# A change to a kernel

A Trainium2 kernel in raw Bass. Each change is traced through the code before it is run; then its result is given, and at the end why.

## The inputs

From the reference program:

~~~python
kernel_name = 'mk_flamingo_gated_d2_seqx_r8_b286d2'
~~~

The reference program's inputs, by name, type and shape:

~~~text
x: float32 [4, 256, 128]
ctx_512: float32 [4, 512, 64]
g_xattn: float32 [2]
g_ffn: float32 [2]
L0_xattn_Wk: float32 [128, 128]
L0_xattn_bk: float32 [128]
L0_xattn_Wq: float32 [128, 128]
L0_xattn_bq: float32 [128]
L0_xattn_Wv: float32 [128, 128]
L0_xattn_bv: float32 [128]
L0_xattn_Wck: float32 [64, 128]
L0_xattn_bck: float32 [128]
L0_xattn_Wcq: float32 [128, 128]
L0_xattn_bcq: float32 [128]
L0_xattn_Wcv: float32 [64, 128]
L0_xattn_bcv: float32 [128]
L0_xattn_Wp: float32 [128, 128]
L0_xattn_bp: float32 [128]
L0_ffn_gate_w: float32 [8, 128]
L0_ffn_wi_gate: float32 [8, 512, 128]
L0_ffn_wi_up: float32 [8, 512, 128]
L0_ffn_wo: float32 [8, 128, 512]
L1_xattn_Wq: float32 [128, 128]
L1_xattn_bq: float32 [128]
L1_xattn_Wk: float32 [64, 128]
L1_xattn_bk: float32 [128]
L1_xattn_Wv: float32 [64, 128]
L1_xattn_bv: float32 [128]
L1_ffn_Wg: float32 [8, 128]
L1_ffn_bg: float32 [8]
L1_ffn_w1: float32 [8, 256, 128]
L1_ffn_w2: float32 [8, 128, 128]
~~~

## The kernel

This version passes the check below. Parts that the changes do not touch are left out, as marked.

~~~python
from contextlib import ExitStack
import concourse.bass as bass
from concourse import mybir
F32 = mybir.dt.float32
BF16 = mybir.dt.bfloat16
U32 = mybir.dt.uint32
ALU = mybir.AluOpType
ACT = mybir.ActivationFunctionType
AX = mybir.AxisListType
P = 128
BANK = 512
EPS = 1e-5
# ... lines 13 to 17 left out
def flamingo_gated_kernel(nc, a, out):
    B, S, D = a["x"].shape
    SC, DC = a["ctx_512"].shape[1:]
    H = 16
    HD = D // H
    SCALE = float(HD) ** -0.5
    NT = B * S // P
    QT = S // P
    NC = B * SC // P
    CT = SC // P
    TOK = B * S
    E = a["L0_ffn_gate_w"].shape[0]
# ... lines 30 to 41 left out
    QUAD = 4
# ... lines 43 to 47 left out
    with ctx:
        def sb(name, shape, dt=F32):
            return ctx.enter_context(nc.sbuf_tensor(name, shape, dt))
        def sem(name):
            return ctx.enter_context(nc.semaphore(name))
        x_sb = sb("x_sb", [P, NT, D])
# ... lines 54 to 74 left out
        tanh_g = sb("tanh_g", [P, 4])
# ... lines 76 to 92 left out
        h_t = sb("h_t", [P, TOK])
# ... lines 94 to 101 left out
        N_P_PARTS = P_BATCHES * 3 * XW // (2 * BANK)
        N_P_MORE = NPT - 2 * (2 * XW // BANK) - N_P_PARTS
        p_more = sb("p_more", [P, N_P_MORE * BANK])
        p_slots = [x.rearrange("p (s n) -> p s n", n=BANK)[:, i, :]
                   for x, m in ((qk[:, :, :].rearrange("p s n -> p (s n)"), 2 * XW // BANK),
                                (qk_r[:, :, :].rearrange("p s n -> p (s n)"), 2 * XW // BANK),
                                (p_more[:, :], N_P_MORE),
                                (parts[:, 0:P_BATCHES].rearrange("p b c n -> p (b c n)")[:, 0:N_P_PARTS * 2 * BANK]
                                 .bitcast(F32), N_P_PARTS)) for i in range(m)]
        ot_sb = sb("ot_sb", [P, BANK])
# ... lines 112 to 118 left out
        y_sb, y_t = h_sb, h_t
        x1_sb = sb("x1_sb", [P, NT, D])
        c_sb = x1_sb[:, :, :].rearrange("p t (u d) -> p (t u) d", d=DC)
# ... lines 122 to 127 left out
        w_top = sb("w_top", [P, 2, NT])
        pick = sb("pick", [P, 2, NT, E])
        pick_b = sb("pick_b", [P, 2, NT, E], BF16)
        comb = sb("comb", [P, NT, E])
# ... lines 132 to 167 left out
        hh1 = q_place(0, 2 * BANK).rearrange("p (s k) -> p s k", s=2)
# ... lines 169 to 174 left out
        sg = qk_r[:, :, SC:SC + BANK]
        acc = k_place(3, 0, NT * D).rearrange("p (t d) -> p t d", t=NT)
        v1 = q_place(AFTER_HH + 6 * D + NC * P, NC * D).rearrange("p (t d) -> p t d", t=NC)
        q1_t = qk[:, :, SC:SC + BANK]
        raw1 = raw1_f.rearrange("p (e m d) -> p e m d", e=E, m=3)
        w1_t = k_place(0, 0, E * 3 * P).rearrange("p (e m f) -> p e m f", e=E, m=3)
# ... lines 181 to 185 left out
        psum = ctx.enter_context(nc.psum_tensor("psum", [P, 8 * BANK], F32))
        def bank(i, n=1):
            return psum[:, i * BANK:(i + n) * BANK]
# ... lines 189 to 215 left out
        mrow_in = [sem(f"mrow_in{n}") for n in range(2 * B)]
        s2_full = sem("s2_full")
        p_in = sem("p_in")
        masked = sem("masked")
        pv_done = sem("pv_done")
        ot_in = sem("ot_in")
        o_full = sem("o_full")
        o_clear = sem("o_clear")
        y_tail = sem("y_tail")
        rec_in = sem("rec_in")
        y_in = sem("y_in")
        xb_in = sem("xb_in")
        yt_full = sem("yt_full")
        yt_in = sem("yt_in")
        gw_in = sem("gw_in")
# ... lines 231 to 237 stand in the diff
        lg_full = [sem(f"lg_full{i}") for i in range(2)]
        gap_in = [sem(f"gap_in{i}") for i in range(2)]
        e_gap_in = [sem(f"e_gap_in{i}") for i in range(2)]
        pick_in = sem("pick_in")
        zeroed = sem("zeroed")
        put_in = sem("put_in")
        back_in = sem("back_in")
        put_out = sem("put_out")
        xs_in = [sem(f"xs_in{e}") for e in range(E)]
        xt_full = sem("xt_full")
        xt_in = sem("xt_in")
        eo_out = [sem(f"eo_out{i}") for i in range(2)]
        got_in = [[sem(f"got_in{s}{k}") for k in range(2)] for s in range(2)]
        count_full = sem("count_full")
        raw_in = [sem(f"raw_in{e}") for e in range(E)]
# ... lines 253 to 255 left out
        gu_full = [sem(f"gu_full{i}") for i in range(2)]
        sg_in = [sem(f"sg_in{i}") for i in range(2)]
        hh_in = [sem(f"hh_in{i}") for i in range(2)]
        dn_full = [sem(f"dn_full{i}") for i in range(2)]
        dn_taken = [sem(f"dn_taken{i}") for i in range(2)]
# ... lines 261 to 270 left out
        stored = sem("stored")
# ... lines 272 to 276 left out
            def link(ins):
                count[0] += 1
                ins.then_inc(s, 1)
                eng.wait_ge(s, count[0])
# ... lines 281 to 298 left out
        NPART = 2 * B
# ... lines 300 to 316 left out
        turn_at = {u[1]: i for i, u in enumerate(pass1) if u[0] == "turn"}
        turn_at[NPART - 1] = len(pass1)
        split_after = {b: max(i for i, u in enumerate(pass1) if u[0] != "turn" and u[1] == b)
# ... lines 320 to 328 left out
        NHT = TOK // BANK
        TPH = BANK // P
# ... lines 331 to 344 left out
        DOWN_AFTER = 1
        KV1_BANK = [2, 3, 4, 5] * 2
        N_IN_LATE = 10
        N_IN_WCK, N_IN_WQ, N_IN_W = 2, 6, 7
        UNITS1 = [(s, e) for s in range(NHT) for e in range(E)]
        CHOOSE_AFTER, WEIGH_AFTER = 2, 3
        HALF_AFTER = 1
        DN_BANK = [6, 7, 1, 0]
        W_BANK = [4, 5]
        HT_BANK, Q1_BANK = [0, 7], [4, 6]
        W1_BANK = [0, 1, 0, 1, 0, 5, 6, 5]
        LAST_DOWN = [6, 7, 1]
        def down_bank(e, t):
            return bank(LAST_DOWN[t] if e == E - 1 else 6)
        WEIGH_AT = 12
# ... lines 360 to 365 stand in the diff
        def every(cat, b, r):
            return cat[r:P:GROUP, b]
        def lay_out_q(b):
            for r in range(NPROD):
                yield every(qcat, b, r), parts[:, b, Q_PART[r], 0:QW]
        def lay_out_k(b, first, end):
            for r in range(NPROD):
                yield every(kcat, b, r)[:, :, first:end], parts[:, b, K_PART[r], QW + first:QW + end]
        SPLIT_DVE = 2
        SPLIT_POOL = 1
        def wait_laid(eng, b):
            eng.wait_ge(cat_in[b], 16 * 2 * NPROD)
            if b == 0:
                eng.wait_ge(self_in, 16 * NPROD)
        NG = NHEAD // QUAD
        STEPS = 3 * QUAD // 2
        TURN_AT, TURN_TAIL = 4, 1
# ... lines 383 to 402 left out
        def _(sp):
            x_in, c_in = a["x"].rearrange("b (t p) d -> p (b t) d", p=P), a["ctx_512"].rearrange("b (t p) d -> p (b t) d", p=P)
            sp.dma_start(x_sb[:, 0:QT, :], x_in[:, 0:QT, :]).then_inc(in_x[0], 16)
            sp.dma_start(c_sb[:, 0:CT, :], c_in[:, 0:CT, :]).then_inc(in_ctx[0], 16)
            for w, name in ((w_q, "Wq"), (w_cq, "Wcq"), (w_k, "Wk")):
                sp.dma_start(w[:, :], a["L0_xattn_" + name]).then_inc(in_wq, 16)
            sp.dma_start(x_sb[:, QT:NT, :], x_in[:, QT:NT, :]).then_inc(in_x[1], 16)
            sp.dma_start(c_sb[:, CT:NC, :], c_in[:, CT:NC, :]).then_inc(in_ctx[1], 16)
            def pad(b):
                for r in (M_ROW, M_ROW + 1):
                    sp.dma_start(every(kcat, b, r), ones_b[:, :]).then_inc(pad_in[b], 16)
                    sp.dma_start(every(qcat, b, r), zeros[:, 0:QW // 2].bitcast(BF16)).then_inc(pad_in[b], 16)
            def lay_out_batch(b):
                sp.wait_ge(parts_in, b + 1)
                for q, k in zip(lay_out_q(b), lay_out_k(b, 0, KW)):
                    for dst, src in (q, k):
                        sp.dma_start(dst, src).then_inc(cat_in[b], 16)
            sp.wait_ge(zero_in, 2)
            pad(0)
            sp.wait_ge(early_in, 1)
            for dst, src in lay_out_k(0, S, KW):
                sp.dma_start(dst, src).then_inc(cat_in[0], 16)
            sp.wait_ge(early_in, 2)
            for dst, src in lay_out_q(0):
                sp.dma_start(dst, src).then_inc(cat_in[0], 16)
            sp.wait_ge(parts_in, 1)
            for dst, src in lay_out_k(0, 0, S):
                sp.dma_start(dst, src).then_inc(self_in, 16)
            count = [0]
            def load(dst, src):
                sp.dma_start(dst, src).then_inc(in_late, 16)
                count[0] += 1
            def load_late():
# ... lines 436 to 440 left out
                load(b1_row[:, :], a["L1_xattn_bq"].unsqueeze(0))
                for w, n in ((w1_k, "k"), (w1_v, "v")):
                    load(w[0:DC, :], a["L1_xattn_W" + n])
                    load(w[DC:DC + 1, :], a["L1_xattn_b" + n].unsqueeze(0))
                assert count[0] == N_IN_LATE, count[0]
            def load_experts(b):
                if b < 3:
                    sp.wait_ge(s2_full, 3 * H * (b + 1))
                for e in (2 * b, 2 * b + 1):
                    for m, w in enumerate(expert_weights(e)):
                        sp.dma_start(raw[e][:, m, :, :], w).then_inc(raw_in[e], 16)
# ... lines 452 to 455 left out
            for n in range(NPART):
                sp.wait_ge(s1_free, turn_at[n] + 1)
                for par in range(PAR):
# ... lines 459 to 461 left out
                    if n % 2 == 0 and par == 0:
                        sp.wait_ge(pad_in[n // 2], 16 * 4)
                    sp.dma_start(dst[:, PP * (n % 2):PP * (n % 2 + 1), :],
# ... lines 465 to 471 left out
                if n in (2, 3):
                    for rows, w in zero_rows[n - 2:n - 1]:
                        n_each = rows.shape[0] * rows.shape[1] // P // w
                        sp.dma_start(rows.rearrange("r d -> (r d)").rearrange("(p m w) -> p m w", p=P, w=w),
                                     zeros[:, 0:w].unsqueeze(1).to_broadcast([P, n_each, w])).then_inc(zeroed, 16)
# ... lines 477 to 479 left out
            sp.wait_ge(pv_done, NG)
            load_experts(3)
            sp.wait_ge(put_out, 16 * 2 * NT)
            for e in range(E):
                first = e * SLOTS
                sp.dma_start(xs[:, e, 0:2, :], rows_in[first:first + 2 * P, :].rearrange("(p t) d -> p t d", t=2))\
                    .then_inc(xs_in[e], 16)
                sp.dma_start(xs[0:ST_ROWS[2], e, 2, :], rows_in[first + 2 * P:first + SLOTS, :]).then_inc(xs_in[e], 16)
            w1 = a["L1_ffn_w1"].rearrange("e (m p) d -> m p e d", m=2)
            raw1_of = [w1[0], w1[1], a["L1_ffn_w2"].rearrange("e d f -> d e f")]
            sp.wait_ge(tr_full[0], 3 * E)
            for m in range(3):
                sp.dma_start(raw1[:, :, m, :], raw1_of[m]).then_inc(raw1_in, 16)
            for i in range(2):
                sp.wait_ge(eo_out[i], 16 * 3 * (E // 2))
            back = rows_back.rearrange("(k t p) d -> k p t d", k=2, p=P)
            for s in range(NHT):
                half = slice(s * TPH, (s + 1) * TPH)
# ... lines 498 to 507 stand in the diff
            made = [0]
            def const(ins):
                made[0] += 1
                ins.then_inc(consts, 1)
                pool.wait_ge(consts, made[0])
            link(pool.memset(ident[:, :], 0.0))
            const(pool.affine_select(out=ident[:, :], in_=ident[:, :], pattern=[[-1, P]], compare_op=ALU.not_equal,
                                     fill=1.0, base=0, channel_multiplier=1))
            const(pool.memset(half_neg[:, :], -0.5))
            const(pool.memset(c_t[DC:DC + 1, 0:SC], 1.0))
            pool.memset(ones_b[:, :], 1.0).then_inc(zero_in, 1)
            def rstd_group(i, first, end):
                tiles = slice(first, end)
                pool.wait_ge(stats_in[i], end)
                link(pool.tensor_scalar(ln_rstd[:, tiles], ln_mv[:, tiles, 1], EPS, None, ALU.add))
# ... lines 523 to 548 left out
            link(pool.tensor_scalar(rank_off[:, :], rank_off[:, :], CAPACITY - 0.5, float(TOK), ALU.is_ge, ALU.mult))
            const(pool.tensor_scalar(rank_off[:, :], rank_off[:, :], -1.0, None, ALU.add))
# ... lines 551 to 562 left out
            def normalise(n):
                pool.wait_ge(rec_in, n + 1)
                link(pool.tensor_tensor(o_n[:, n % 2].rearrange("p k h d -> p (k h) d"),
                                        o_sb[:, n % 2].rearrange("p k h d -> p (k h) d")[:, :, 0:HD],
                                        o_rec[:, n % 2].rearrange("p k h -> p (k h)").unsqueeze(2)
                                        .to_broadcast([P, 2 * QT * QUAD, HD]), ALU.mult))
                b, at = n // (H // QUAD), n % (H // QUAD) * QUAD * HD
                pool.tensor_tensor(y_sb[:, QT * b:QT * (b + 1), at:at + QUAD * HD],
                                   o_n[:, n % 2, 0:QT].rearrange("p t h d -> p t (h d)"),
                                   o_n[:, n % 2, QT:2 * QT].rearrange("p t h d -> p t (h d)"),
                                   ALU.add).then_inc(y_in, 1)
            def add_bias():
                pool.wait_ge(in_late, 16 * N_IN_LATE)
                pool.wait_ge(tanh_in, 1)
                link(pool.tensor_tensor(b_p[:, :], b_p[:, :], bp_v[:, :], ALU.add))
                link(pool.tensor_scalar(bp_g[:, :], b_p[:, :], tanh_g[:, 0:1], None, ALU.mult))
                pool.tensor_tensor(x1_sb[:, :, :], x_sb[:, :, :], bp_g[:, :].unsqueeze(1).to_broadcast([P, NT, D]),
                                   ALU.add).then_inc(xb_in, 1)
            def split_max(n):
                pool.wait_ge(s1_free, split_after[n] + 1)
                whole = nmax[:, n % 2].rearrange("p t r q k -> p (t r) (q k)")
                part = [nmax_p[:, n % 2, :, i, :] for i in range(3)]
                link(pool.tensor_copy(part[0], whole))
                link(pool.tensor_tensor(nmax_r[:, :, :], whole, part[0], ALU.subtract))
# ... lines 587 to 621 left out
            for e in range(E):
                pool.wait_ge(dn_taken[0], e + 1)
                for t in range(NST):
                    if e == E - 1 and t > 0:
                        pool.wait_ge(dn_taken[0], E + t)
# ... lines 627 to 634 left out
        def _(act):
# ... lines 636 to 641 left out
            act.dma_start(w_ck[DC:DC + 1, :], a["L0_xattn_bck"].unsqueeze(0)).then_inc(in_wck, 16)
            for c, name in ((B_Q, "bq"), (B_CQ, "bcq"), (B_K, "bk")):
                act.dma_start(b_rows[c:c + 1, :], a["L0_xattn_" + name].unsqueeze(0)).then_inc(in_wq, 16)
# ... lines 645 to 649 left out
            for j, (kind, i) in enumerate(jobs):
                if j == job_at("k", 0) + 1:
                    load(w_v[:, :], a["L0_xattn_Wv"])
                    load(bv_col[:, :], a["L0_xattn_bv"].unsqueeze(1))
                    load(w_cv[0:DC, :], a["L0_xattn_Wcv"])
                    load(w_cv[DC:DC + 1, :], a["L0_xattn_bcv"].unsqueeze(0))
# ... lines 656 to 671 left out
                if kind == "ct":
                    act.activation(c_t[0:DC, i * BANK:(i + 1) * BANK], src[0:DC, :], ACT.Copy).then_inc(job_act, 1)
                elif kind == "xt":
                    act.activation(h_t[:, i * S:(i + 1) * S], src[:, 0:S], ACT.Copy).then_inc(job_act, 1)
# ... lines 676 to 700 left out
            act.activation(tanh_g[:, :], gates[:, :], ACT.Tanh).then_inc(tanh_in, 1)
# ... lines 702 to 708 left out
            for i in range(N_P_PARTS):
                for n in range(i * 2 * BANK // (3 * XW), ((i + 1) * 2 * BANK - 1) // (3 * XW) + 1):
# ... lines 711 to 718 left out
            for u in range(3 * NHEAD):
                head, w = 2 * (u // 6) + u % 2, (S + P if u % 6 < 2 else BANK)
# ... lines 721 to 732 left out
            def take_ht(i):
                act.wait_ge(ht_full[i], 1)
                act.activation(h_t[:, 0:BANK], bank(0), ACT.Copy).then_inc(ht_act[i], 1)
# ... lines 736 to 744 left out
            def routed_experts():
                def take_down(e):
                    act.wait_ge(dn_full[0], e + 1)
                    if e >= 2:
                        act.wait_ge(eo_out[e % 2], 48 * (e // 2))
                    act.activation(eo[:, e % 2, 0:2], bank(6)[:, 0:2 * D].rearrange("p (t d) -> p t d", t=2), ACT.Copy)
                    for side in range(2):
                        ins = act.activation(eo[0:HALF, e % 2, 2, side * HALF:(side + 1) * HALF],
                                             bank(6)[side * HALF:(side + 1) * HALF, 2 * D:2 * D + HALF], ACT.Copy)
                    ins.then_inc(dn_taken[0], 1)
                for e in range(E):
                    for f in range(NF0):
                        i = NF0 * e + f
                        act.wait_ge(gu_full[0], i + 1)
                        if i >= 2:
                            act.wait_ge(hh_in[0], i - 1)
                        act.activation(sg[:, i % 2, 0:SLOTS], bank(2 + 2 * (i % 2))[:, 0:SLOTS],
                                       ACT.Silu).then_inc(sg_in[0], 1)
                        if f == DOWN_AFTER and e > 0:
                            take_down(e - 1)
                act.wait_ge(eo_out[(E - 1) % 2], 48 * ((E - 1) // 2))
                for t in range(NST - 1):
                    act.wait_ge(dn_full[0], E + t)
                    act.activation(eo[:, (E - 1) % 2, t], down_bank(E - 1, t)[:, t * D:(t + 1) * D],
                                   ACT.Copy).then_inc(dn_taken[0], 1)
                act.wait_ge(dn_full[0], E + 2)
                for side in range(2):
                    ins = act.activation(eo[0:HALF, (E - 1) % 2, 2, side * HALF:(side + 1) * HALF],
                                         down_bank(E - 1, 2)[side * HALF:(side + 1) * HALF, 2 * D:2 * D + HALF], ACT.Copy)
                ins.then_inc(dn_taken[0], 1)
# ... lines 775 to 787 stand in the diff
                take_weights(n // 3, n % 3)
            routed_experts()
            for j in range(2 * B):
                act.wait_ge(kv1_full, j + 1)
                src = bank(KV1_BANK[j])
                if j < B:
                    act.activation(k1_t[:, j * BANK:(j + 1) * BANK], src, ACT.Copy).then_inc(kv1_act, 1)
                else:
                    dst = v1[:, CT * (j - B):CT * (j - B + 1), :]
                    act.activation(dst, src.rearrange("p (t d) -> p t d", t=CT), ACT.Copy).then_inc(kv1_act, 1)
            act.activation(table[:, :], half_neg[:, 0:1], ACT.Exp)
            def take_weights1(e):
                act.wait_ge(tr_full[1], e + 1)
                act.activation(w1_t[:, e], bank(W1_BANK[e])[:, 0:3 * P].rearrange("p (m f) -> p m f", m=3),
                               ACT.Copy).then_inc(wt_in[1], 1)
            for e in range(E - 3):
                take_weights1(e)
            def take_rows(s):
                act.wait_ge(ht_full[2], s + 1)
                act.activation(h_t[:, s * BANK:(s + 1) * BANK], bank(HT_BANK[s]), ACT.Copy).then_inc(ht_act[2], 1)
# ... lines 808 to 828 left out
        def _(dve):
# ... lines 830 to 834 left out
            def halves(s):
                return range(s * TPH, (s + 1) * TPH)
# ... lines 837 to 843 left out
            def normalise(i, s, x):
                dve.wait_ge(rstd_in[i], s + 1)
                for t in range(*groups_of(i)[s]):
                    dve.tensor_scalar(h_sb[:, t, :], x[:, t, :], ln_mv[:, t, 0:1], ln_rstd[:, t:t + 1],
                                      ALU.subtract, ALU.mult).then_inc(h_in[i], 1)
            dve.memset(zeros[:, :], 0.0).then_inc(zero_in, 1)
            dve.wait_ge(in_x[0], 16)
            statistics(0, 0, x_sb)
            dve.wait_ge(in_wck, 16 * N_IN_WCK)
            permute(w_perm[0:DC + 1, 3, :], w_ck)
            normalise(0, 0, x_sb)
# ... lines 855 to 858 left out
            statistics(0, 1, x_sb)
            def split(b, first, end, last):
                cols = slice(first, end)
                link(dve.tensor_copy(parts[:, b, 0, cols], qk[:, b, cols]))
                ins = dve.tensor_tensor(qk_r[:, b, cols], qk[:, b, cols], parts[:, b, 0, cols], ALU.subtract)
# ... lines 864 to 868 left out
                link(dve.tensor_copy(parts[:, b, 1, cols], qk_r[:, b, cols]))
                ins = dve.tensor_tensor(parts[:, b, 2, cols], qk_r[:, b, cols], parts[:, b, 1, cols], ALU.subtract)
# ... lines 871 to 873 left out
            statistics(0, 2, x_sb)
            normalise(0, 1, x_sb)
            dve.wait_ge(job_act, taken_count(job_at("q", 0)))
            split(0, 0, QW, False)
            normalise(0, 2, x_sb)
# ... lines 879 to 884 left out
            def split_max(n):
                dve.wait_ge(s1_free, split_after[n] + 1)
                whole = nmax[:, n % 2].rearrange("p t r q k -> p (t r) (q k)")
                part = [nmax_p[:, n % 2, :, i, :] for i in range(3)]
                link(dve.tensor_copy(part[0], whole))
                link(dve.tensor_tensor(nmax_r[:, :, :], whole, part[0], ALU.subtract))
# ... lines 891 to 902 left out
            for n in range(TAIL):
                at = min(pass1_before(STEPS * (n + 2) + TURN_AT) + 1, split_after[NPART - 1])
                sums_after.setdefault(at, []).append(n)
            for i, u in enumerate(pass1):
# ... lines 907 to 929 left out
            def divide_last(n):
# ... lines 931 to 934 left out
                link(dve.tensor_tensor(o_n[:, n % 2], turned[:, :, :, 0:HD],
                                       o_rec[:, n % 2].unsqueeze(3).to_broadcast([P, 2 * QT, QUAD, HD]), ALU.mult))
                b, at = n // (H // QUAD), n % (H // QUAD) * QUAD * HD
                dve.tensor_tensor(y_sb[:, QT * b:QT * (b + 1), at:at + QUAD * HD],
                                  o_n[:, n % 2, 0:QT].rearrange("p t h d -> p t (h d)"),
                                  o_n[:, n % 2, QT:2 * QT].rearrange("p t h d -> p t (h d)"),
                                  ALU.add).then_inc(y_tail, 1)
            def take_rows_turned(dst, full, taken, pieces):
                for number, place, at, first, end in pieces:
                    dve.wait_ge(full, number)
                    dve.tensor_copy(dst[:, first * P:end * P], bank(place)[:, at:at + (end - first) * P]).then_inc(taken, 1)
            def add_projected(number, place, at, first, end):
                rows = x1_sb[:, first:end, :].rearrange("p t d -> p (t d)")
                dve.wait_ge(proj_full, number)
                dve.scalar_tensor_tensor(out=rows, in0=bank(place)[:, at:at + (end - first) * P], scalar=tanh_g[:, 0:1], in1=rows,
                                         op0=ALU.mult, op1=ALU.add).then_inc(x1_in, 1)
            def take_ht(i):
                dve.wait_ge(ht_full[i], 2)
                dve.tensor_copy(h_t[:, BANK:TOK], bank(1)).then_inc(ht_dve[i], 1)
            def choose(layer, group=0, first=0, end=NT):
                tiles, n = slice(first, end), end - first
# ... lines 956 to 959 left out
                else:
                    link(dve.tensor_tensor(lg[:, tiles, :], src, b_g[:, :].unsqueeze(1).to_broadcast([P, n, E]), ALU.add))
                for t in range(first, end):
                    ins = dve.max(top[:, t, :], lg[:, t, :])
                link(ins)
                dve.tensor_tensor(gap[:, tiles], top[:, tiles, 1], top[:, tiles, 0], ALU.subtract).then_inc(gap_in[layer], 1)
                for t in range(first, end):
                    ins = dve.max_index(top_i[:, t, :], top[:, t, :], lg[:, t, :])
                link(ins)
                link(dve.tensor_copy(top_f[:, :, tiles], top_i[:, tiles, 0:2].rearrange("p t k -> p k t")))
                link(dve.tensor_tensor(pick[:, :, tiles, :],
                                       iota_e[:, :].unsqueeze(1).unsqueeze(1).to_broadcast([P, 2, n, E]),
                                       top_f[:, :, tiles].unsqueeze(3).to_broadcast([P, 2, n, E]), ALU.is_equal))
                if layer == 0:
                    dve.tensor_copy(pick_b[:, :, tiles, :], pick[:, :, tiles, :]).then_inc(pick_in, 1)
            def weigh(layer):
                dve.wait_ge(e_gap_in[layer], 1)
                link(dve.tensor_scalar(w_top[:, 1, :], e_gap[:, :], 1.0, None, ALU.add))
# ... lines 978 to 987 stand in the diff
            def route(group, first, end):
                n = end - first
                def of(x):
                    return x[:, :, first:end]
                link(dve.scalar_tensor_tensor(out=of(slot_base), in0=of(top_f), scalar=float(SLOTS),
                                              in1=of(slot_base), op0=ALU.mult, op1=ALU.add))
                dve.wait_ge(count_full, group + 1)
                link(dve.tensor_tensor(chosen[:, :, first:end, :],
                                       bank(COUNT_BANK[group])[:, 0:2 * n * E].rearrange("p (k t e) -> p k t e", k=2, t=n),
                                       pick[:, :, first:end, :], ALU.mult))
                link(dve.tensor_reduce(of(cnt), chosen[:, :, first:end, :], AX.X, ALU.add))
                dve.tensor_scalar(of(valid), of(cnt), float(CAPACITY) + 0.5, None, ALU.is_le)
                link(dve.tensor_tensor(of(slot), of(slot_base), of(cnt), ALU.add))
                link(dve.scalar_tensor_tensor(out=of(put_f), in0=of(valid), scalar=-FAR, in1=of(slot),
                                              op0=ALU.mult, op1=ALU.add))
                link(dve.tensor_scalar(of(put_f), of(put_f), FAR, None, ALU.add))
                dve.tensor_copy(of(put_at), of(put_f)).then_inc(put_in, 1)
            def weigh_routed():
                weigh(0)
                link(dve.tensor_tensor(flat(w_top), flat(w_top), flat(valid), ALU.mult))
                link(dve.tensor_scalar(flat(w_top), flat(w_top), tanh_g[:, 2:3], None, ALU.mult))
            def ways_back():
                for e in range(E):
                    dve.wait_ge(xs_in[e], 16 * 2)
                for rows, tiles in ((slice(0, P), slice(0, 2)), (slice(0, ST_ROWS[2]), slice(2, NST))):
                    number = xs[rows, :, tiles, D]
                    f, n = back_f[rows, :, tiles], tiles.stop - tiles.start
                    link(dve.tensor_scalar(f, number, 0.0, FAR, ALU.is_equal, ALU.mult))
                    link(dve.tensor_tensor(f, f, number, ALU.add))
                    link(dve.tensor_tensor(f, f, rank_off[rows, tiles].unsqueeze(1)
                                           .to_broadcast([rows.stop, E, n]), ALU.add))
                    dve.tensor_copy(back_at[rows, :, tiles], f).then_inc(back_in, 1)
            def routed_experts():
# ... lines 1021 to 1024 left out
                for e in range(E):
                    for f in range(NF0):
                        i = NF0 * e + f
                        dve.wait_ge(sg_in[0], i + 1)
                        if f == 0 and e >= 2:
                            dve.wait_ge(dn_full[0], e - 1)
                        dve.tensor_tensor(hh[:, e % 2, f, 0:SLOTS], bank(3 + 2 * (i % 2))[:, 0:SLOTS],
                                          sg[:, i % 2, 0:SLOTS], ALU.mult).then_inc(hh_in[0], 1)
                        if f == 2 and e + 1 < E:
                            take_rows(e + 1)
                    if e == 0:
                        ways_back()
                for s in range(NHT):
                    dve.wait_ge(got_in[s][0], 16)
                    for t in halves(s):
                        ins = dve.scalar_tensor_tensor(out=x_sb[:, t, :], in0=got[:, 0, t, :],
                                                       scalar=w_top[:, 0, t:t + 1], in1=x1_sb[:, t, :],
                                                       op0=ALU.mult, op1=ALU.add)
                    link(ins)
                    dve.wait_ge(got_in[s][1], 16)
                    for t in halves(s):
                        ins = dve.scalar_tensor_tensor(out=x_sb[:, t, :], in0=got[:, 1, t, :],
                                                       scalar=w_top[:, 1, t:t + 1], in1=x_sb[:, t, :],
                                                       op0=ALU.mult, op1=ALU.add)
                    link(ins)
                    if s == 1:
# ... lines 1051 to 1079 stand in the diff
                    dve.tensor_tensor(hh1[:, i % 2, :], bank(3 + 2 * (i % 2)), sg[:, i % 2, :],
                                      ALU.mult).then_inc(hh_in[1], 1)
                    if i == HALF_AFTER - 1:
                        normalise(3, 1, x1_sb)
                    if i == HALF_AFTER:
                        take_ht(3)
                    if i == CHOOSE_AFTER:
                        choose(1)
                    if i == WEIGH_AFTER:
                        weigh(1)
# ... lines 1090 to 1096 stand in the diff
            dve.wait_ge(s1_full, len(pass1) + 1)
            take_turned(NPART - 1, bank(0))
            divide_last(TAIL)
            take_rows_turned(y_t, yt_full, yt_in, ((1, 0, 0, 0, 4), (2, 1, 0, 4, EARLY)))
            dve.tensor_copy(gw_t[:, :, :], bank(1)[:, GW_AT:GW_AT + 2 * E].rearrange("p (l e) -> p l e", l=2))
            dve.tensor_copy(b1_col[:, :], bank(1)[:, GW_AT + 2 * E:GW_AT + 2 * E + 1]).then_inc(gw_in, 1)
            dve.wait_ge(xb_in, 1)
            take_values(TAIL + 1)
            add_projected(1, 0, 0, 0, 4)
            add_projected(2, 1, 2 * P, 4, EARLY)
            dve.wait_ge(x1_in, 2)
            statistics(1, 0, x1_sb)
            divide_last(TAIL + 1)
            normalise(1, 0, x1_sb)
            take_values(TAIL + 2)
            take_rows_turned(h_t, ht_full[1], ht_dve[1], ((1, 0, 0, 0, 4), (2, 1, 0, 4, EARLY)))
# ... lines 1113 to 1122 left out
            statistics(1, 1, x1_sb)
            normalise(1, 1, x1_sb)
            take_rows_turned(h_t, ht_full[1], ht_dve[1], ((3, 0, 0, EARLY, NT),))
# ... lines 1126 to 1132 left out
            def add_values(t):
                dve.wait_ge(o1_full, t + 1)
                dve.scalar_tensor_tensor(out=x1_sb[:, t, :], in0=bank(4 + t % 2)[:, 0:D], scalar=s1_rec[:, t:t + 1],
                                         in1=x_sb[:, t, :], op0=ALU.mult, op1=ALU.add).then_inc(x3_in, 1)
                if t % TPH == TPH - 1:
                    dve.wait_ge(x3_in, t + 1)
                    statistics(3, t // TPH, x1_sb)
            max1(0)
            normalise(2, 1, x_sb)
            for t in range(NT):
# ... lines 1143 to 1149 left out
                link(dve.tensor_tensor(s1_rec[:, t:t + 1], s1_rec[:, t:t + 1], tanh_g[:, 1:2], ALU.mult))
                if t >= 1:
                    add_values(t - 1)
                if t == NT - 2:
                    normalise(3, 0, x1_sb)
# ... lines 1155 to 1157 left out
        def _(pe):
            pe.wait_ge(consts, 1)
            def project(j):
# ... lines 1161 to 1176 left out
                elif kind == "q":
                    wait_taken(pe, job_at("xt", i))
                    for c in range(2):
                        ins = pe.matmul(dst[:, c * S:(c + 1) * S], w_perm[:, c, :],
                                        h_t[:, i * S:(i + 1) * S], start=True, stop=True)
                elif kind == "k":
                    ins = pe.matmul(dst[:, 0:S], w_perm[:, 2, :],
                                    h_t[:, i * S:(i + 1) * S], start=True, stop=True)
# ... lines 1185 to 1191 left out
                elif kind == "v":
                    if i == 0:
                        pe.wait_ge(in_w, 16 * N_IN_W)
                    for t in range(QT):
                        tok = (QT * i + t) * P
                        ins = pe.matmul(dst[:, t * P:(t + 1) * P], h_t[:, tok:tok + P], w_v[:, :],
# ... lines 1198 to 1216 left out
            def pass1_unit(i):
# ... lines 1218 to 1232 left out
                if kind != "cross":
                    w = BANK // heads
                    for turn in range(2):
                        for n in range(heads):
                            for par in range(PAR):
                                rows = slice(64 * par, 64 * par + 64)
                                shift = slice(64 * (1 + par - turn), 64 * (1 + par - turn) + P)
# ... lines 1240 to 1242 left out
                for n in range(heads):
                    for par in range(PAR):
                        half = slice(64 * par, 64 * par + 64)
                        q, k = qcat[half, b, heads * g + n], kcat[half, b, heads * g + n]
# ... lines 1247 to 1256 left out
            def scores2(step):
# ... lines 1258 to 1264 left out
                for c in range(2):
                    for par in range(PAR):
                        half = slice(64 * par, 64 * par + 64)
                        dst, q, k = s2_bank(s2_place[2 * step + par]), qcat[half, b, g], kcat[half, b, g]
# ... lines 1269 to 1278 left out
            def values(n, r, heads=range(QUAD)):
# ... lines 1280 to 1291 left out
                for j in heads:
# ... lines 1293 to 1295 left out
                    if r < 2:
                        p = p[:, (0 if r == 0 else S):(S if r == 0 else S + P)]
                        cols, v = slice(r * P, S), QT * b + r
                    else:
                        c = r - 2
                        p = p[:, (c % 2) * S:(c % 2 + 1) * S]
                        cols, v = slice(S, 2 * S), NT + CT * b + c
                    ins = pe.matmul(bank(o_bank(n))[32 * j:32 * j + HA, cols], v_aug[:, v, h, :], p,
# ... lines 1304 to 1345 left out
            def project_rows(taken, place, at, first, end):
                pe.wait_ge(yt_in, taken)
                for t in range(first, end):
                    ins = pe.matmul(bank(place)[:, at + (t - first) * P:at + (t - first + 1) * P], y_t[:, t * P:(t + 1) * P], w_p[:, :],
                                    start=True, stop=True)
                ins.then_inc(proj_full, 1)
            def route_rows(taken, place, first, end):
                pe.wait_ge(ht_dve[1], taken)
                for t in range(first, end):
                    ins = pe.matmul(bank(place)[:, t * E:(t + 1) * E], h_t[:, t * P:(t + 1) * P], gw_t[:, 0, :],
# ... lines 1356 to 1428 left out
            def transpose_half(i, s):
                for t in range(TPH):
                    pe.wait_ge(h_in[i], s * TPH + t + 1)
                    ins = pe.transpose(bank(s)[:, t * P:(t + 1) * P], h_sb[:, s * TPH + t, :], ident[:, :])
                ins.then_inc(ht_full[i], 1)
            def router():
                for t in range(NT):
                    pe.wait_ge((ht_act if t < TPH else ht_dve)[3], 1)
                    ins = pe.matmul(bank(LG_BANK[1][0])[:, t * E:(t + 1) * E], h_t[:, t * P:(t + 1) * P], gw_t[:, 1, :],
                                    start=True, stop=True)
                ins.then_inc(lg_full[1], 1)
            def routed_experts():
# ... lines 1441 to 1448 left out
                def go_down(e):
                    pe.wait_ge(wt_in[0], 3 * (e + 1))
                    pe.wait_ge(hh_in[0], NF0 * (e + 1))
                    if e > 0:
                        pe.wait_ge(dn_taken[0], e)
                    last = e == E - 1
                    for t in range(NST - 1):
                        for f in range(NF0):
                            ins = pe.matmul(down_bank(e, t)[:, t * D:(t + 1) * D], hh[:, e % 2, f, t * P:(t + 1) * P],
                                            w_t[e][:, 2, f * P:(f + 1) * P], start=(f == 0), stop=(f == NF0 - 1))
                        if last:
                            ins.then_inc(dn_full[0], 1)
                    for f in range(NF0):
                        for side in range(2):
                            first = f * P + side * HALF
                            ins = pe.matmul(down_bank(e, 2)[side * HALF:(side + 1) * HALF, 2 * D:2 * D + HALF],
                                            hh[:, e % 2, f, 2 * P:SLOTS], w_t[e][:, 2, first:first + HALF],
                                            start=(f == 0), stop=(f == NF0 - 1), skip_group_check=True)
                    ins.then_inc(dn_full[0], 1)
                transpose_rows(0)
                for e in range(E):
                    for f in range(NF0):
# ... lines 1471 to 1476 left out
                        if i >= 2:
                            pe.wait_ge(hh_in[0], i - 1)
                        for m in range(2):
                            ins = pe.matmul(bank(2 + 2 * (i % 2) + m)[:, 0:SLOTS], w_t[e][:, m, f * P:(f + 1) * P],
                                            xs_t[:, e % 2, :], start=True, stop=True)
                        ins.then_inc(gu_full[0], 1)
                        if f == DOWN_AFTER and e > 0:
                            go_down(e - 1)
                        if f == 2 and e + 1 < E:
                            transpose_rows(e + 1)
                go_down(E - 1)
            def dense_experts():
                transpose_half(3, 0)
                def go_down(n):
                    s, e = UNITS1[n]
                    pe.wait_ge(hh_in[1], n + 1)
                    if n >= 4:
                        pe.wait_ge(dn_taken[1], n - 3)
                    for t in range(TPH):
# ... lines 1496 to 1502 stand in the diff
                        pe.wait_ge(x3_in, NT)
                    if i >= 2:
                        pe.wait_ge(hh_in[1], i - 1)
                    for m in range(2):
                        ins = pe.matmul(bank(2 + 2 * (i % 2) + m), w1_t[:, e, m, :],
                                        h_t[:, s * BANK:(s + 1) * BANK], start=True, stop=True)
                    ins.then_inc(gu_full[1], 1)
                    if i == HALF_AFTER:
                        transpose_half(3, 1)
                        router()
                    elif i == HALF_AFTER + 1:
                        for n in range(i):
# ... lines 1515 to 1521 stand in the diff
            turn_weights(3)
            count_rows(1, EARLY, NT)
            turn_weights(3 * E - turned[0])
            routed_experts()
            def context(j):
                if j >= 4:
                    pe.wait_ge(kv1_act, j - 3)
                dst = bank(KV1_BANK[j])
                if j < B:
                    ins = pe.matmul(dst, w1_k[:, :], c_t[:, j * SC:(j + 1) * SC], start=True, stop=True)
                else:
                    for c in range(CT):
                        tok = (CT * (j - B) + c) * P
                        ins = pe.matmul(dst[:, c * P:(c + 1) * P], c_t[:, tok:tok + P], w1_v[:, :],
                                        start=True, stop=True)
# ... lines 1537 to 1541 left out
            pe.wait_ge(dn_taken[0], E + 2)
# ... lines 1543 to 1552 left out
            def turn_half(s):
                for t in range(TPH):
                    pe.wait_ge(h_in[2], s * TPH + t + 1)
                    ins = pe.transpose(bank(HT_BANK[s])[:, t * P:(t + 1) * P], h_sb[:, s * TPH + t, :], ident[:, :])
                ins.then_inc(ht_full[2], 1)
            def queries1(s):
# ... lines 1559 to 1561 left out
                pe.matmul(bank(Q1_BANK[s]), w1_q[:, :], h_t[:, s * BANK:(s + 1) * BANK],
# ... lines 1563 to 1569 left out
            def scores1(t):
                pe.wait_ge(q1_act, t // TPH + 1)
# ... lines 1572 to 1574 left out
                pe.matmul(bank(t % 2), q1_t[:, t // TPH, t % TPH * P:(t % TPH + 1) * P], k1_t[:, b * SC:(b + 1) * SC],
# ... lines 1576 to 1625 left out
~~~

## The check

Each version is built for the chip and then run in the instruction-level simulator with its race detector on. The run must end, and the outputs must be finite and agree with the reference within bounds. A version can fail by a data race, a semaphore race, a deadlock, NaN or inf, wrong values, a read of memory that it has not written, or a refusal by the build. The simulator fills memory that was never written with NaN and refuses most reads of bytes that still belong to an earlier tile.

## Change 1, to the kernel above

~~~diff
--- before.py
+++ after.py
@@ -231,7 +231,6 @@
         proj_full = sem("proj_full")
         x1_in = sem("x1_in")
         x3_in = sem("x3_in")
-        x4_in = sem("x4_in")
         ht_full = [sem(f"ht_full{i}") for i in range(4)]
         ht_act = [sem(f"ht_act{i}") for i in range(4)]
         ht_dve = [sem(f"ht_dve{i}") for i in range(4)]
@@ -360,6 +359,9 @@
         def taken_after(i):
             return 0 if i < WEIGH_AFTER else min(i, 2 * (i - WEIGH_AFTER) + 1)
         LG_BANK = [(1, 3), (0,)]
+        LAST_UNIT = NHT * E - 1
+        LAST_PIECES = 2
+        PIECE, TPP = BANK // LAST_PIECES, TPH // LAST_PIECES
         COUNT_BANK = [0, 7]
         GW_AT = 2 * P
         RSTD_AFTER, RSTD_PUT = 3 * H + 2 * QUAD - 1, 8
@@ -498,10 +500,11 @@
                 for k in range(2):
                     sp.dma_start(got[:, k, half, :], back[k, :, half, :]).then_inc(got_in[s][k], 16)
             out_v = out.rearrange("b (t p) d -> p (b t) d", p=P)
-            for s in range(NHT):
-                sp.wait_ge(x4_in, s + 1)
-                sp.dma_start(out_v[:, s * TPH:(s + 1) * TPH, :], x_sb[:, s * TPH:(s + 1) * TPH, :]).then_inc(stored, 16)
-            sp.wait_ge(stored, 16 * NHT)
+            done_tiles = [(0, TPH)] + [(TPH + c * TPP, TPH + (c + 1) * TPP) for c in range(LAST_PIECES)]
+            for n, (first, end) in enumerate(done_tiles):
+                sp.wait_ge(dn_taken[1], E if n == 0 else LAST_UNIT + n)
+                sp.dma_start(out_v[:, first:end, :], x_sb[:, first:end, :]).then_inc(stored, 16)
+            sp.wait_ge(stored, 16 * len(done_tiles))
         @block.gpsimd
         def _(pool):
             link = linker(pool, pool_step)
@@ -775,13 +778,19 @@
             def dense_experts():
                 take_ht(3)
                 act.activation(table[:, :], half_neg[:, 0:1], ACT.Silu)
-                for i in range(len(UNITS1)):
+                for i in range(LAST_UNIT):
                     act.wait_ge(gu_full[1], i + 1)
                     if i >= 2:
                         act.wait_ge(hh_in[1], i - 1)
                     act.activation(sg[:, i % 2, :], bank(2 + 2 * (i % 2)), ACT.Silu).then_inc(sg_in[1], 1)
                     if i == WEIGH_AFTER:
                         weigh(1)
+                act.wait_ge(hh_in[1], LAST_UNIT - 1)
+                for c in range(LAST_PIECES):
+                    cols = slice(c * PIECE, (c + 1) * PIECE)
+                    act.wait_ge(gu_full[1], LAST_UNIT + c + 1)
+                    act.activation(sg[:, LAST_UNIT % 2, cols], bank(2 + 2 * ((LAST_UNIT + c) % 2))[:, cols],
+                                   ACT.Silu).then_inc(sg_in[1], 1)
             for n in range(3 * E):
                 if n == WEIGH_AT:
                     weigh(0)
@@ -978,10 +987,11 @@
                 link(dve.reciprocal(w_top[:, 0, :], w_top[:, 1, :]))
                 link(dve.tensor_tensor(w_top[:, 1, :], w_top[:, 0, :], e_gap[:, :], ALU.mult))
             def combine():
-                link(dve.tensor_tensor(pick[:, :, :, :].rearrange("p k t e -> p (k t) e"),
-                                       pick[:, :, :, :].rearrange("p k t e -> p (k t) e"),
-                                       w_top[:, :, :].rearrange("p k t -> p (k t)").unsqueeze(2)
-                                       .to_broadcast([P, 2 * NT, E]), ALU.mult))
+                link(dve.scalar_tensor_tensor(out=pick[:, :, :, :].rearrange("p k t e -> p (k t) e"),
+                                              in0=pick[:, :, :, :].rearrange("p k t e -> p (k t) e"),
+                                              scalar=tanh_g[:, 3:4],
+                                              in1=w_top[:, :, :].rearrange("p k t -> p (k t)").unsqueeze(2)
+                                              .to_broadcast([P, 2 * NT, E]), op0=ALU.mult, op1=ALU.mult))
                 link(dve.tensor_tensor(comb[:, :, :], pick[:, 0, :, :], pick[:, 1, :, :], ALU.add))
             def flat(x):
                 return x[:, :, :].rearrange("p k t -> p (k t)")
@@ -1051,29 +1061,23 @@
                         normalise(2, 0, x_sb)
                     statistics(2, s, x_sb)
             def dense_experts():
+                def add_down(n, t, c=0):
+                    s, e = UNITS1[n]
+                    at = s * TPH + t
+                    return dve.scalar_tensor_tensor(out=x_sb[:, at, :] if e == E - 1 else acc[:, at, :],
+                                                    in0=bank(DN_BANK[(n + c) % 4])[:, t * P:(t + 1) * P],
+                                                    scalar=comb[:, at, e:e + 1],
+                                                    in1=x1_sb[:, at, :] if e == 0 else acc[:, at, :],
+                                                    op0=ALU.mult, op1=ALU.add)
                 def take_down(n):
                     s, e = UNITS1[n]
                     dve.wait_ge(dn_full[1], n + 1)
                     if e > 0:
                         dve.wait_ge(dn_taken[1], n)
                     for t in range(TPH):
-                        src, dst = bank(DN_BANK[n % 4])[:, t * P:(t + 1) * P], acc[:, s * TPH + t, :]
-                        weight = comb[:, s * TPH + t, e:e + 1]
-                        if e == 0:
-                            ins = dve.tensor_scalar(dst, src, weight, None, ALU.mult)
-                        else:
-                            ins = dve.scalar_tensor_tensor(out=dst, in0=src, scalar=weight, in1=dst,
-                                                           op0=ALU.mult, op1=ALU.add)
+                        ins = add_down(n, t)
                     ins.then_inc(dn_taken[1], 1)
-                    if e == E - 1:
-                        dve.wait_ge(dn_taken[1], n + 1)
-                        half = slice(s * TPH, (s + 1) * TPH)
-                        whole = "p t d -> p (t d)"
-                        dve.scalar_tensor_tensor(out=x_sb[:, half, :].rearrange(whole),
-                                                 in0=acc[:, half, :].rearrange(whole), scalar=tanh_g[:, 3:4],
-                                                 in1=x1_sb[:, half, :].rearrange(whole),
-                                                 op0=ALU.mult, op1=ALU.add).then_inc(x4_in, 1)
-                for i in range(len(UNITS1)):
+                for i in range(LAST_UNIT):
                     dve.wait_ge(sg_in[1], i + 1)
                     if i >= 2:
                         dve.wait_ge(dn_full[1], i - 1)
@@ -1090,7 +1094,21 @@
                         combine()
                     for n in range(taken_after(i - 1), taken_after(i)):
                         take_down(n)
-                take_down(len(UNITS1) - 1)
+                n = LAST_UNIT
+                dve.wait_ge(dn_full[1], n - 1)
+                for c in range(LAST_PIECES):
+                    cols = slice(c * PIECE, (c + 1) * PIECE)
+                    dve.wait_ge(sg_in[1], n + c + 1)
+                    dve.tensor_tensor(hh1[:, n % 2, cols], bank(3 + 2 * ((n + c) % 2))[:, cols], sg[:, n % 2, cols],
+                                      ALU.mult).then_inc(hh_in[1], 1)
+                    if c == 0:
+                        take_down(n - 1)
+                dve.wait_ge(dn_taken[1], n)
+                for c in range(LAST_PIECES):
+                    dve.wait_ge(dn_full[1], n + c + 1)
+                    for t in range(c * TPP, (c + 1) * TPP):
+                        ins = add_down(n, t, c)
+                    ins.then_inc(dn_taken[1], 1)
             dve.wait_ge(s1_free, len(pass1))
             dve.memset(bank(O_BANKS[1]), 0.0).then_inc(o_clear, 1)
             take_values(TAIL)
@@ -1496,7 +1514,7 @@
                         ins = pe.matmul(bank(DN_BANK[n % 4])[:, t * P:(t + 1) * P], hh1[:, n % 2, t * P:(t + 1) * P],
                                         w1_t[:, e, 2, :], start=True, stop=True)
                     ins.then_inc(dn_full[1], 1)
-                for i, (s, e) in enumerate(UNITS1):
+                for i, (s, e) in enumerate(UNITS1[:LAST_UNIT]):
                     if e == 0:
                         pe.wait_ge([ht_act, ht_dve][s][3], 1)
                     if i == 1:
@@ -1515,7 +1533,24 @@
                             go_down(n)
                     elif i > HALF_AFTER + 1:
                         go_down(i - 1)
-                go_down(len(UNITS1) - 1)
+                n = LAST_UNIT
+                s, e = UNITS1[n]
+                pe.wait_ge(hh_in[1], n - 1)
+                for c in range(LAST_PIECES):
+                    first = s * BANK + c * PIECE
+                    for m in range(2):
+                        ins = pe.matmul(bank(2 + 2 * ((n + c) % 2) + m)[:, c * PIECE:(c + 1) * PIECE], w1_t[:, e, m, :],
+                                        h_t[:, first:first + PIECE], start=True, stop=True)
+                    ins.then_inc(gu_full[1], 1)
+                    if c == 0:
+                        go_down(n - 1)
+                for c in range(LAST_PIECES):
+                    pe.wait_ge(hh_in[1], n + c + 1)
+                    pe.wait_ge(dn_taken[1], n + c - 3)
+                    for t in range(c * TPP, (c + 1) * TPP):
+                        ins = pe.matmul(bank(DN_BANK[(n + c) % 4])[:, t * P:(t + 1) * P],
+                                        hh1[:, n % 2, t * P:(t + 1) * P], w1_t[:, e, 2, :], start=True, stop=True)
+                    ins.then_inc(dn_full[1], 1)
             turn_rows(h_sb, h_ready, ht_full[1], 0, EARLY, NT)
             turn_weights(1)
             route_rows(3, LG_BANK[0][1], EARLY, NT)
~~~

### Trace

1. The diff, hunk by hunk.
 - The semaphore `x4_in` goes.
 - `LAST_UNIT`, `LAST_PIECES`, `PIECE` and `TPP` are added.
 - SP stores three pieces of `x_sb`, gated on `dn_taken[1]`.
 - ACT's loop stops before the last unit, then does two Silu pieces into `sg`.
 - `combine()` folds `tanh_g[:, 3:4]` into `pick`.
 - DVE gets `add_down`, which starts from `x1_sb` and ends in `x_sb`; the final gate-and-add is removed.
 - DVE gets a two-piece tail.
 - PE's loop stops before the last unit, and a two-piece tail is added with banks 4,5 / 2,3 and down banks 0 / 6.

2. Sizes. `W1_BANK` has 8 entries, so E = 8. `KV1_BANK` has 8 entries and is walked by `range(2 * B)`, so B = 4. `HT_BANK` has two entries for two halves, so NHT = 2, TOK = 1024, NT = 8, TPH = 4. `UNITS1` then has 16 units, `LAST_UNIT` = 15, `PIECE` = 256 and `TPP` = 2. `done_tiles` is (0,4), (4,6), (6,8), which covers all eight tiles once.

3. `x4_in`. Its printed increment (DVE) and wait (SP) both go. No printed line still names it.

4. SP's waits. `dn_taken[1]` is incremented only by DVE: once per `take_down(n)` and once per tail piece. `take_down(7)` brings it to 8 = E, unit 14 to 15, the pieces to 16 and 17. SP waits for 8, then 15+1 = 16, then 17. Is half 0 of `x_sb` complete at 8? Unit 7 is (s=0, e=7), and `add_down` writes tiles 0 to 3 to `x_sb`. The increment rides on the last of the four. The Trainium skill's PSUM page calls VectorE's queue strict FIFO, and an engine-attached update fires on completion, so the three earlier writes precede it. At 16, tiles 4 and 5 are written; at 17, tiles 6 and 7. The final wait is 16 * 3 = 48 for three DMAs. This closes.

5. Do later DVE writes touch what SP is reading? After 8 the remaining `x_sb` writes are to tiles 4 to 7, while the first DMA reads tiles 0 to 3. The second DMA reads 4, 5 while DVE writes 6, 7. They are disjoint.

6. ACT. The loop covers i = 0..14, so `sg_in[1]` reaches 15, and `weigh(1)` at i = 3 is kept. The tail waits `hh_in[1]` >= 14, meaning DVE has finished unit 13, the last user of `sg[:, 1]`. Piece 0 waits `gu_full` 16 and reads bank 2+2*(15%2) = 4, columns 0:256. Piece 1 waits 17 and reads bank 2+2*(16%2) = 2, columns 256:512. `sg_in` becomes 16 and 17.

7. PE gate and up matmuls. The loop at i = 14 wrote banks 2,3 and then ran `go_down(13)`. The tail waits `hh_in` >= 14, which frees banks 4,5: unit 13's DVE product waited for ACT's Silu of it. Piece 0 writes banks 4,5 at 0:256 from `h_t[:, 512:768]`; `gu_full` = 16. Piece 1 writes banks 2,3 at 256:512 from `h_t[:, 768:1024]`. Could unit 14's readers still be in banks 2,3, given no new wait stands directly before piece 1? Between the pieces stands `go_down(14)`, whose first line is `pe.wait_ge(hh_in[1], n + 1)`, i.e. 15. That value follows DVE's product of unit 14, which itself followed `sg_in` 15. Both readers are finished, and that line closes the question.

8. PE down matmuls. Piece 0 waits `hh_in` 16 and `dn_taken` 15+0-3 = 12; bank `DN_BANK[3]` = 0 was last used by unit 11, whose take gives 12. Piece 1 waits `hh_in` 17 and `dn_taken` 13; bank `DN_BANK[0]` = 6 was last used by unit 12, whose take gives 13. Piece 0 reads hh1 columns 0:256 and piece 1 reads 256:512, matching what DVE has written at those counts. Each matmul starts and stops its own group, so a start that clears bits elsewhere in the bank harms no sum.

9. DVE loop and tail. `taken_after` gives 1 at i=3, 3 at i=4, 5 at i=5, 6 at i=6 and 14 at i=14. The loop thus takes units 0..13. The tail waits `dn_full` 14 (unit 13's down matmuls have read `hh1[:, 1]`). Piece 0 waits `sg_in` 16 and reads bank 3+2 = 5 at 0:256. Then `take_down(14)` waits `dn_full` 15 and `dn_taken` 14, reading bank 1. Piece 1 waits `sg_in` 17 and reads bank 3 at 256:512. After `dn_taken` 15, piece 0 waits `dn_full` 16 and reads bank 0 columns 0:256 (t = 0,1); piece 1 waits 17 and reads bank 6 columns 256:512 (t = 2,3). Each bank agrees with PE's.

10. Bank conflicts in the tail. While PE writes 2,3, ACT reads 4 and DVE reads 5 or 1. While PE writes 0, DVE reads 1 or 3 and ACT reads 2. When PE writes 6, DVE can be reading 0. Splitting piece 0 and piece 1 over different down banks is what keeps that last pair apart. No two engines share a bank.

11. Deadlock. DVE's `take_down(14)` needs PE's `go_down(14)`, which needs `hh_in` 15 and `dn_taken` 11; both come from DVE's loop. ACT piece 1 needs `gu_full` 17, which follows `go_down(14)` on PE and needs nothing from `take_down(14)`. PE's down piece 0 needs `hh_in` 16, issued before `take_down(14)`; piece 1 needs 17, issued after it. No cycle is formed.

12. Arithmetic of the gate. `combine()` now yields `comb` = tanh * weight, and every unit adds comb * down. With e = 0 starting at `x1_sb` and e = 7 writing `x_sb`, the result is x1 + tanh * sum, as before apart from rounding.

13. New reads. Is `x1_sb` ready for e = 0? `add_values` writes it on DVE with `x3_in`, and `dve.wait_ge(x3_in, t + 1)` for t = 3 and 7 covers all tiles; the same-engine hazard on the vector page is closed by that wait. For acc, `take_down` with e > 0 waits `dn_taken` n, and the tail waits 15 before its first read. `tanh_g` column 3 is produced by the four-column Tanh that signals `tanh_in`; Pool waits on it before `xb_in`, which DVE awaits.

14. Operand legality. `add_down` has one PSUM input and one SBUF tensor, the permitted count. `combine()`'s two SBUF tensors start at partition 0, shapes [P,16,8] alike, and the scalar is [P,1]. Both instructions in `combine()` stay linked, so `comb` is visible.

15. Weighing. No fault follows from the printed lines. The riskiest new access is PE's piece 1 into banks 2,3, closed by `go_down(14)`'s wait for `hh_in[1]` >= 15. The forecast is that the version passes.

Verdict before the run: it passes the check (chance of passing: 94 in 100).

### Result

The version passed the check. It also gave the right result on a Trainium2 chip.

## Why change 1 passed

A near version failed with a data race:

~~~text
PsumBankConflict: PSUM bank conflict (core 0): Activation READ(psum) and the earlier PE WRITE(psum) both use PSUM bank 4, partitions 0-31, and nothing orders them: the earlier instruction is PE instruction #2022 and engine Activation is only synchronized with PE instructions through #2017.
Prior Instruction I-5227 :  PE Matmult out=[dt.float32@psum_set+2304:[[4096, 128], [1, 256]]] in=[dt.float32@h_t_set+768:[[1024, 128], [1, 256]], dt.float32@kcat_set+2688:[[12288, 128], [1, 128]]] start_tensor_calc=True stop_tensor_calc=True tile_size=(128, 128) tile_position=(0, 0) 
[cut]
~~~

From that version to this one (the hunks that bear on the fault; 2 others are left out):

~~~diff
--- before.py
+++ after.py
@@ -790,5 +790,5 @@
                     cols = slice(c * PIECE, (c + 1) * PIECE)
                     act.wait_ge(gu_full[1], LAST_UNIT + c + 1)
-                    act.activation(sg[:, LAST_UNIT % 2, cols], bank(2 + 2 * (LAST_UNIT % 2))[:, cols],
+                    act.activation(sg[:, LAST_UNIT % 2, cols], bank(2 + 2 * ((LAST_UNIT + c) % 2))[:, cols],
                                    ACT.Silu).then_inc(sg_in[1], 1)
             for n in range(3 * E):
@@ -1100,5 +1100,5 @@
                     cols = slice(c * PIECE, (c + 1) * PIECE)
                     dve.wait_ge(sg_in[1], n + c + 1)
-                    dve.tensor_tensor(hh1[:, n % 2, cols], bank(3 + 2 * (n % 2))[:, cols], sg[:, n % 2, cols],
+                    dve.tensor_tensor(hh1[:, n % 2, cols], bank(3 + 2 * ((n + c) % 2))[:, cols], sg[:, n % 2, cols],
                                       ALU.mult).then_inc(hh_in[1], 1)
                     if c == 0:
@@ -1540,15 +1540,15 @@
                     first = s * BANK + c * PIECE
                     for m in range(2):
-                        ins = pe.matmul(bank(2 + 2 * (n % 2) + m)[:, c * PIECE:(c + 1) * PIECE], w1_t[:, e, m, :],
+                        ins = pe.matmul(bank(2 + 2 * ((n + c) % 2) + m)[:, c * PIECE:(c + 1) * PIECE], w1_t[:, e, m, :],
                                         h_t[:, first:first + PIECE], start=True, stop=True)
                     ins.then_inc(gu_full[1], 1)
                     if c == 0:
                         go_down(n - 1)
-                pe.wait_ge(dn_taken[1], n - 3)
                 for c in range(LAST_PIECES):
                     pe.wait_ge(hh_in[1], n + c + 1)
+                    pe.wait_ge(dn_taken[1], n + c - 3)
                     for t in range(c * TPP, (c + 1) * TPP):
-                        ins = pe.matmul(bank(DN_BANK[n % 4])[:, t * P:(t + 1) * P], hh1[:, n % 2, t * P:(t + 1) * P],
-                                        w1_t[:, e, 2, :], start=True, stop=True)
+                        ins = pe.matmul(bank(DN_BANK[(n + c) % 4])[:, t * P:(t + 1) * P],
+                                        hh1[:, n % 2, t * P:(t + 1) * P], w1_t[:, e, 2, :], start=True, stop=True)
                     ins.then_inc(dn_full[1], 1)
             turn_rows(h_sb, h_ready, ht_full[1], 0, EARLY, NT)
~~~

The easiest place to break is the last unit's second gate matmul piece. PE issues it after `go_down(n - 1)` with no wait for ACT's Silu of piece 0. In the near version both pieces used `bank(2 + 2 * (n % 2) + m)`, so with n = 15 piece 1 wrote bank 4.

The message shows that write: `psum_set+2304` is 4 * 512 + 256, and `h_t_set+768` is piece 1's `first`. ACT was ordered only through #2017, likely piece 0's second matmul, whose `gu_full[1]` value is 16. Four matmuls of `go_down(14)` then lead to #2022. The reader is likely ACT's piece 0 Silu of bank 4, columns 0:256. The columns are disjoint, but the Trainium skill's PSUM page counts a collision by bank and quadrant, not by address.

The passing version uses `2 + 2 * ((n + c) % 2) + m`: piece 0 in banks 4 and 5, piece 1 in 2 and 3. ACT's and DVE's reads shift by the same `c`. Unit 14, the last user of 2 and 3, is finished because `go_down(14)` first runs `pe.wait_ge(hh_in[1], n + 1)`, which is 15. The near version on a chip: not run.

The trace in hindsight. The forecast was right. Step 7 decided it: piece 0 in banks 4 and 5, piece 1 in 2 and 3, with unit 14's readers closed by `go_down(14)`'s wait for `hh_in[1]` >= 15. Step 10 completed it by placing ACT on bank 4 while PE writes 2 and 3, the pair whose shared bank failed in the near version. Step 10's list is incomplete: while PE writes 2 and 3, DVE can also still be in `take_down(13)`, which reads bank 7, and no conflict follows. The near version's message bears out TOK and E from step 2: its `h_t_set` row of 1024 agrees with TOK = 1024, and `kcat_set+2688` is 7 * 384, so e = 7 of 8. Step 13 needs the call of `add_values` for the last tile, which is not among the printed lines.

To carry over. When a unit is split into pieces so that engines overlap inside it, check each piece's PSUM bank, not its columns, against what the other engines may still be reading. Follow the waits inside any call that stands between the pieces.
